# A change to a kernel

A Trainium2 kernel in raw Bass. Each change is traced through the code before it is run; then its result is given, and at the end why.

## The inputs

From the reference program:

~~~python
kernel_name = 'mk_flamingo_gated_d1_seqx_r4_84b567'
~~~

The reference program's inputs, by name, type and shape:

~~~text
x: float32 [32, 256, 256]
ctx_1024: float32 [32, 77, 256]
mask_BxS2_ik0: int32 [32, 77]
g_xattn: float32 [1]
g_ffn: float32 [1]
L0_xattn_Wq: float32 [256, 256]
L0_xattn_bq: float32 [256]
L0_xattn_Wk: float32 [256, 256]
L0_xattn_bk: float32 [256]
L0_xattn_Wv: float32 [256, 256]
L0_xattn_bv: float32 [256]
L0_xattn_Wfc: float32 [256, 256]
L0_xattn_bfc: float32 [256]
L0_ffn_gate_kernel: float32 [256, 8]
L0_ffn_w0_kernel: float32 [8, 256, 512]
L0_ffn_w1_kernel: float32 [8, 256, 512]
L0_ffn_wo_kernel: float32 [8, 512, 256]
~~~

## The kernel

This version passes the check below. Parts that the changes do not touch are left out, as marked.

~~~python
from contextlib import ExitStack
import concourse.bass as bass
from concourse import mybir
F32 = mybir.dt.float32
BF16 = mybir.dt.bfloat16
F32R = mybir.dt.float32r
I32 = mybir.dt.int32
U32 = mybir.dt.uint32
ALU = mybir.AluOpType
ACT = mybir.ActivationFunctionType
AX_X = mybir.AxisListType.X
P = 128
EPS = 1e-5
MASKED = -1e10
TOP_K = 2
ROW = 2
def flamingo_gated_layer(nc, x, ctx_in, mask, g_xattn, g_ffn, Wq, bq, Wk, bk, Wv, bv, Wfc, bfc,
                         gate_kernel, w0, w1, wo, out):
    B, S, D = x.shape
    K2 = ctx_in.shape[1]
    HD = 16
    H = D // HD
    QT = S // P
    NT = B * QT
    DC = D // P
    E, _, F = w0.shape
    FC = F // P
    scale = float(HD) ** -0.5
    assert QT == 2 and DC == 2 and B % 4 == 0
    HB = 512 // K2
    HC = P // HD
    S_BANKS = [(n, h, min(HB, H - h)) for n, h in enumerate(range(0, H, HB))]
# ... lines 33 to 36 left out
    HK = H * K2
    CH = -(-HK // P)
# ... lines 39 to 49 left out
    NQ = E * DC
    QW = 2 * F + FC // DC * D
    FR = QW // F
    assert FR == 3 and FC // DC * D == F and NQ == B // 2
    EARLY = 2 * DC
    split_w = nc.dram_tensor("split_weights", [NQ, P, 2 * QW], F32, kind="Internal").ap()
    with ExitStack() as ctx, ExitStack() as attention:
        memory = ctx
        def sb(name, shape, dt=F32):
            return memory.enter_context(nc.sbuf_tensor(name, shape, dt))
        def ps(name, shape, dt=F32):
            return ctx.enter_context(nc.psum_tensor(name, shape, dt))
        def sem(name):
            return ctx.enter_context(nc.semaphore(name))
        ident = sb("ident", [P, P])
        table_i = sb("table_i", [1, 2 * MOE_T], I32)
        texp_i, tblk_i = table_i[:, 0:MOE_T], table_i[:, MOE_T:2 * MOE_T]
        et = sb("et", [P, 2, RW])
        hs = sb("hs", [P, F])
        ey = sb("ey", [P, 2, D])
        eid = sb("eid", [P, 4], I32)
        ewt = sb("ewt", [P, 4])
# ... lines 72 to 81 stand in the diff
        gates = sb("gates", [P, 2])
        tanhg = sb("tanhg", [P, 2])
        upper = sb("upper", [P, P], BF16)
        ones = sb("ones", [P, P], BF16)
        valid = sb("valid", [P, B * K2], BF16)
        masked = sb("masked", [P, B * K2], BF16)
        own_i = sb("own_i", [P, HC], I32)
        own_f = sb("own_f", [P, HC])
        own_lt = sb("own_lt", [P, HC])
        own = sb("own", [P, HC])
        pick_key = sb("pick_key", [K2, 3 * K2], BF16)
        head_i = sb("head_i", [P, CH, H], I32)
        head_f = sb("head_f", [P, CH, H])
        head_lt = sb("head_lt", [P, CH, H])
        head_of = sb("head_of", [P, CH, 3])
        token_id = sb("token_id", [P, NT])
        token_i = sb("token_i", [P, NT], I32)
        expert_i = sb("expert_i", [P, 2, E], I32)
        expert_f = sb("expert_f", [P, 2, E])
# ... lines 101 to 104 left out
        pad_i = sb("pad_i", [P, 1], I32)
# ... lines 106 to 120 left out
        prob = sb("prob", [P, 2, CH * P])
# ... lines 122 to 156 left out
        slot = sb("slot", [P, 4, TOP_K], I32)
        base_i = sb("base_i", [P, E], I32)
        cnt_i = sb("cnt_i", [P, E], I32)
        nt_i = sb("nt_i", [P, E], I32)
        nt_f = sb("nt_f", [P, E])
        past = sb("past", [P, 2, 2, E])
        found = sb("found", [P, 2, 2])
# ... lines 164 to 171 stand in the diff
        banks4 = ps("banks4", [P, 4, 512])
        psS, psK, psY = banks4[:, 0:3], banks4[:, 3], banks4[:, 3, D:2 * D]
        psT = ps("psT", [P, 512])
# ... lines 175 to 186 stand in the diff
        k_ps, k_sb, q_ps, q_sb, v_ps, v_sb = (sem(n) for n in ("k_ps", "k_sb", "q_ps", "q_sb", "v_ps", "v_sb"))
        q_lo, k_raw, k_hi = sem("q_lo"), sem("k_raw"), sem("k_hi")
        half_done = sem("half_done")
        neg1_done, neg2_done = sem("neg1_done"), sem("neg2_done")
        v_nat, v_part, v_rest = sem("v_nat"), sem("v_part"), sem("v_rest")
        s_ps, s_max, s_sub, p_done = sem("s_ps"), sem("s_max"), sem("s_sub"), sem("p_done")
        s_neg, s_heads = sem("s_neg"), sem("s_heads")
        t_ps, t_sb, o_ps, o_rec, o_sb = sem("t_ps"), sem("t_sb"), sem("o_ps"), sem("o_rec"), sem("o_sb")
        oT_ps, oT_sb, y_ps, x1_done = sem("oT_ps"), sem("oT_sb"), sem("y_ps"), sem("x1_done")
        stat2, mvar2, eps2, rstd2, xn2_done = sem("stat2"), sem("mvar2"), sem("eps2"), sem("rstd2"), sem("xn2_done")
        n2T_ps, n2T_sb, g_ps, r_ps = sem("n2T_ps"), sem("n2T_sb"), sem("g_ps"), sem("r_ps")
        l_cp, l_max, l_idx, l_idf, l_oh, l_any, gap_done = (
            sem(n) for n in ("l_cp", "l_max", "l_idx", "l_idf", "l_oh", "l_any", "gap_done"))
        egap_done, w_sum, w_rec, w_one, w_done = (sem(n) for n in ("egap_done", "w_sum", "w_rec", "w_one", "w_done"))
        pos_done, base_done, pick_done, slotf_done, slot_done = (
            sem(n) for n in ("pos_done", "base_done", "pick_done", "slotf_done", "slot_done"))
        row_copy, row_id = sem("row_copy"), sem("row_id")
        passed = {e.engine: sem(f"passed{n}") for n, e in enumerate((nc.sync, nc.gpsimd, nc.vector))}
        tab, tab_ps, tab_done = sem("tab"), sem("tab_ps"), sem("tab_done")
# ... lines 206 to 212 stand in the diff
        PEELED = 2
        def batches(eng, body):
            for b in range(PEELED * UNR):
                body(b, b % UNR, b // UNR)
# ... lines 217 to 222 stand in the diff
            turns = n // unroll
            assert n - turns * unroll >= 2
            for u in range(unroll):
                body(u, u, 0)
            with eng.Fori(1, turns) as it:
                for u in range(unroll):
                    body(it * unroll + u, u, it)
            for u in range(n - turns * unroll):
                body(turns * unroll + u, u, turns)
        def known(v, least):
            return not isinstance(v, int) or v >= least
        def below(v, end):
            return not isinstance(v, int) or v < end
        def after(eng, *waits):
            for done, v in waits:
                eng.wait_ge(done, v)
            if waits:
                eng.sem_inc(passed[eng.engine], 1)
        def pad_experts(eng, experts):
            eng.wait_ge(tab, 1)
# ... lines 243 to 248 stand in the diff
        block = ctx.enter_context(nc.Block())
        @block.sync
        def _(sp):
            def load_batch(b, u):
                sp.dma_start(xb[:, u], x_t[b] if isinstance(b, int) else x_t[bass.ds(b, 1)].rearrange("o p t d -> p (o t) d")).then_inc(x_in[u], 16)
                sp.dma_start(cb[:, u], ctx_in[b] if isinstance(b, int) else ctx_in[bass.ds(b, 1)].rearrange("o k d -> k (o d)")).then_inc(ctx_in_s[u], 16)
# ... lines 255 to 262 stand in the diff
            sp.wait_ge(dv_const, 2)
            for s in range(SPARE):
                t0 = (E * REGION + s) * P
                sp.dma_start(routed[t0:t0 + P, :], pad_rows[:]).then_inc(pad_out, 16)
            def load_piece(q):
                for n, w in enumerate((w0, w1)):
                    rows_ = w.rearrange("e k f -> (e k) f")
                    sp.dma_start(w_raw[:, n], rows_[bass.ds(q * P, P), :]).then_inc(raw_w, 16)
                rows_ = wo.rearrange("e k d -> (e k) d")
                src = rows_[bass.ds(q * 2 * P, 2 * P), :].rearrange("(o p) d -> p o d", o=2)
                sp.dma_start(w_raw[:, 2].rearrange("p (o d) -> p o d", o=2), src).then_inc(raw_w, 16)
            def store_piece(q):
                sp.wait_ge(w_lo, FR * (q + 1))
# ... lines 276 to 284 stand in the diff
                dst = out[i * P:(i + 1) * P, :] if isinstance(i, int) else out[bass.ds(i * P, P), :]
                sp.dma_start(dst, x1[:, slot_]).then_inc(x1_out[slot_], 16)
            def batch(b, u, n):
                if below(b, B - 2):
                    after(sp, (xn_done, QT * (b + 1)))
                    after(sp, (xg_done, QT * (b + 1)))
                    after(sp, (ctxT_ps, b + 1))
                    load_batch(b + 2, u)
# ... lines 293 to 313 stand in the diff
            for done in (*scattered, tab_done):
                sp.wait_ge(done, 32 * NT // 4 if done is not tab_done else 1)
            for done in et_in:
                sp.wait_ge(done, 16)
            sp.wait_ge(split_out, 16 * NQ)
            for q in range(EARLY, NQ):
                for part in range(2):
                    fetch_part(q, part)
        @block.gpsimd
        def _(gp):
            gp.memset(ident[:], 0.0).then_inc(iota_done, 1)
            gp.wait_ge(iota_done, 1)
            gp.affine_select(out=ident[:], in_=ident[:], compare_op=ALU.not_equal, fill=1.0, base=0,
                             pattern=[[-1, P]], channel_multiplier=1).then_inc(ident_done, 1)
            gp.iota(head_i[:], [[P, CH], [-K2, H]], base=0, channel_multiplier=1).then_inc(iota_done, 1)
            gp.iota(own_i[:], [[-HD, HC]], base=0, channel_multiplier=1).then_inc(iota_done, 1)
            gp.iota(token_i[:], [[P, NT]], base=0, channel_multiplier=1).then_inc(iota_done, 1)
            gp.iota(expert_i[:], [[0, 2], [1, E]], base=0, channel_multiplier=0).then_inc(iota_done, 1)
# ... lines 332 to 334 left out
            gp.affine_select(out=upper[:], in_=upper[:], compare_op=ALU.is_gt, fill=0.0, base=0,
                             pattern=[[1, P]], channel_multiplier=-1).then_inc(ident_done, 1)
            def rstd_1(b):
                after(gp, (mvar1, QT * (b + 1)))
                gp.tensor_scalar(ve1[:], mv1[:, :, 1], EPS, 1.0, ALU.add, ALU.mult).then_inc(eps1, 1)
                gp.tensor_scalar(neg1[:], mv1[:, :, 0], 0.0, -1.0, ALU.add, ALU.mult).then_inc(eps1, 1)
                if known(b, 1):
                    gp.wait_ge(xn_done, QT * b)
                gp.wait_ge(eps1, 2 * (b + 1))
                gp.tensor_tensor(rs1[:], ve1[:], half_neg[:], ALU.pow).then_inc(neg1_done, 1)
                gp.wait_ge(neg1_done, b + 1)
                gp.tensor_tensor(shift1[:], neg1[:], rs1[:], ALU.mult).then_inc(rstd1, 1)
            def spread_keys(b, u):
                after(gp, *([(s_ps, QT * (b - 1))] if known(b, 2) else []))
                gp.tensor_copy(mrow[:, u], masked[:, bass.ds(b * K2, K2)]).then_inc(mrow_done, 1)
                gp.wait_ge(k_sb, b + 1)
                for a, c in ((a, c) for a in range(2) for c in range(DC)):
                    gp.tensor_tensor(kbd[:, u, a, c], kT2[:, a, c].bitcast(F32).rearrange("p (o k) -> p o k", o=1).to_broadcast([P, HC, K2]),
                                     own[:].rearrange("p (h o) -> p h o", o=1).to_broadcast([P, HC, K2]), ALU.mult).then_inc(kbd_done, 1)
            def residual(b, u, n):
                gp.wait_ge(x_in[u], 16 * (n + 1))
                if known(b, 2):
                    gp.wait_ge(x1_done, QT * (b - 1))
                for t in range(QT):
# ... lines 359 to 367 stand in the diff
                gp.tensor_scalar(ve2[:], mv2[:, 1:2], EPS, 1.0, ALU.add, ALU.mult).then_inc(eps2, 1)
                gp.tensor_scalar(neg2[:], mv2[:, 0:1], 0.0, -1.0, ALU.add, ALU.mult).then_inc(eps2, 1)
                if known(i, 1):
                    gp.wait_ge(xn2_done, i)
# ... lines 372 to 374 left out
                gp.tensor_tensor(shift2[:], neg2[:], rs2[:], ALU.mult).then_inc(rstd2, 1)
            def number_rows(i, u4):
                after(gp, (xn2_done, i + 1))
                gp.tensor_copy(rows[:, u4, :, D], token_id[:, bass.ds(i, 1)].to_broadcast([P, TOP_K])).then_inc(row_id, 1)
            def weigh(i, u4):
                after(gp, (egap_done, i + 1))
                gp.tensor_scalar(wsum[:], egap[:], 1.0, 1.0, ALU.add, ALU.mult).then_inc(w_sum, 1)
# ... lines 382 to 384 left out
                gp.tensor_tensor(rows[:, u4, 0, D + 1:D + 2], wrec[:], tanhg[:, 1:2], ALU.mult).then_inc(w_one, 1)
                gp.wait_ge(w_one, i + 1)
                gp.tensor_tensor(rows[:, u4, 1, D + 1:D + 2], rows[:, u4, 0, D + 1:D + 2], egap[:], ALU.mult).then_inc(w_done, 1)
            def scatter(i, u4):
                after(gp, (slot_done, i + 1), (w_done, i + 1), (row_copy, i + 1), (row_id, i + 1))
                for k in range(TOP_K):
                    gp.indirect_dma_start(out=routed, out_offset=bass.IndirectOffsetOnAxis(ap=slot[:, u4, k:k + 1], axis=0),
                                          in_=rows[:, u4, k, :], in_offset=None).then_inc(scattered[u4], 16)
            def split_low(q, r):
                after(gp, (w_hi, FR * q + r + 1))
                gp.tensor_tensor(w_part[:, 1, r], w_raw[:, r], w_part[:, 0, r].bitcast(F32), ALU.subtract).then_inc(w_lo, 1)
            def batch(b, u, n):
                more, more2 = below(b, B - 1), below(b, B - 2)
                for t in range(QT):
# ... lines 399 to 408 left out
                    if t == 0 and more2:
                        rstd_1(b + 2)
# ... lines 411 to 419 left out
                    if u4 >= 4 - FR and not last:
                        split_low(n, u4 - (4 - FR))
            batches(gp, batch)
            rstd_2(NT - 1)
            scatter(NT - 4, 0)
            scatter(NT - 3, 1)
            number_rows(NT - 2, 2)
# ... lines 427 to 433 stand in the diff
                gp.dma_start(et[:, u % 2], routed[bass.ds(r * P, P), :]).then_inc(et_in[u % 2], 16)
            def load_rows(t, u):
                after(gp, (etT_ps, t - 1), (eid_done, 2 * (t - 1)))
                load_block(block_of(t), u)
            def add_rows(t, u):
                after(gp, (ey_done, t + 1), (eid_done, 2 * (t + 1)), *([(added, 16 * t)] if known(t, 1) else []))
                gp.indirect_dma_start(out=out, out_offset=bass.IndirectOffsetOnAxis(ap=eid[:, u:u + 1], axis=0),
                                      in_=ey[:, u % 2, :], in_offset=None, compute_op=ALU.add).then_inc(added, 16)
            gp.wait_ge(tab_done, 1)
            first = [block_of(0), block_of(1)]
            for done in x1_out:
                gp.wait_ge(done, 16 * B)
# ... lines 446 to 448 left out
            for u in range(2):
                load_block(first[u], u)
            def tile(t, u, q):
                if below(t, MOE_T - 2):
                    load_rows(t + 2, u + 2)
                if known(t, 2):
                    add_rows(t - 2, (u - 2) % 4)
            tiles(gp, tile)
            for t in range(MOE_T - 2, MOE_T):
                add_rows(t, t % 4)
# ... lines 459 to 478 stand in the diff
                    act.wait_ge(v_nat, b)
                act.copy(ctxT[:].rearrange("p c k -> p (c k)"), psK[:, 0:DC * K2]).then_inc(ctxT_sb, 1)
            def norm_1(b, u):
                act.wait_ge(rstd1, b + 1)
                if known(b, 1):
                    act.wait_ge(xT_ps, b)
                for t in range(QT):
                    act.activation(xn[:, t], xb[:, u, t], ACT.Identity, bias=shift1[:, t:t + 1], scale=rs1[:, t:t + 1]).then_inc(xn_done, 1)
            def x_evac(b):
                act.wait_ge(xT_ps, b + 1)
                act.copy(xnT[:].rearrange("p c s -> p (c s)"), psA[:]).then_inc(xT_sb, 1)
            def q_evac(b, u):
                act.wait_ge(q_ps, b + 1)
                for a in range(DC):
                    act.activation(qT[:, u, 0, a], psA[:, a * S:(a + 1) * S], ACT.Identity, bias=bias[:, 0, a:a + 1]).then_inc(q_sb, 1)
            def t_evac(i, g):
# ... lines 495 to 498 left out
                act.copy(probT[:, c0:c1].rearrange("p c q -> p (c q)"), psT[:, 0:(c1 - c0) * P]).then_inc(t_sb, 1)
            def exp_scores(i, t):
                act.wait_ge(s_neg, i + 1)
                for j, h in enumerate(range(S_FULL * HB, H)):
                    act.activation(prob[:, t, h * K2:(h + 1) * K2], psS[:, S_FULL, j * K2:(j + 1) * K2], ACT.Exp,
                                   bias=neg_mx[:, t, j:j + 1], scale=scale).then_inc(s_heads, 1)
                act.wait_ge(s_sub, i + 1)
                shifted = prob[:, t, 0:S_FULL * HB * K2]
                act.activation(shifted, shifted, ACT.Exp, scale=scale).then_inc(p_done, 1)
            def norm_2(i, t, u4, n):
# ... lines 509 to 511 left out
                act.activation(rows[:, u4, 0, 0:D], x1[:, t], ACT.Identity, bias=shift2[:], scale=rs2[:]).then_inc(xn2_done, 1)
            def n2_evac(i):
                act.wait_ge(n2T_ps, i + 1)
                act.copy(xn2T[:].rearrange("p c q -> p (c q)"), row_bank(i)[:, 0:D]).then_inc(n2T_sb, 1)
            def l_evac(i):
# ... lines 517 to 519 left out
                act.copy(logit[:], row_bank(i)[:, D:D + E]).then_inc(l_cp, 1)
# ... lines 521 to 525 left out
            def o_evac(i):
                act.wait_ge(oT_ps, i + 1)
                for c in range(DC):
                    act.activation(onT[:, c], psY[:, c * P:(c + 1) * P], ACT.Identity, bias=bias[:, 2, c:c + 1]).then_inc(oT_sb, 1)
            def split_high(q, r):
                act.wait_ge(raw_w, 16 * 3 * (q + 1))
                if known(q, 1):
                    act.wait_ge(split_out, 16 * q)
                act.copy(w_part[:, 0, r], w_raw[:, r]).then_inc(w_hi, 1)
            def copy_row(i, u4):
                act.wait_ge(xn2_done, i + 1)
                act.copy(rows[:, u4, 1, 0:D], rows[:, u4, 0, 0:D]).then_inc(row_copy, 1)
            def v_first(b):
                act.wait_ge(v_nat, b + 1)
# ... lines 540 to 549 stand in the diff
            t_evac(0, 0)
            def batch(b, u, n):
                more, more2 = below(b, B - 1), below(b, B - 2)
                for t in range(QT):
                    i = b * QT + t
# ... lines 555 to 560 left out
                    if t == 0 and more:
                        q_evac(b + 1, 1 - u)
# ... lines 563 to 574 left out
                    if u4 >= 4 - FR:
# ... lines 576 to 598 left out
            def e_evac(t, u):
                act.wait_ge(etT_ps, t + 1)
                act.copy(etT[:, u % 2, 0].rearrange("p c q -> p (c q)"), psG[:, 0:D]).then_inc(etT_hi, 1)
            def silu(t, u):
# ... lines 603 to 605 left out
                act.activation(hs[:], banks4[:, u % 2], ACT.Silu).then_inc(hs_done, 1)
            def g_evac(t):
# ... lines 608 to 610 left out
                act.copy(hgT[:, 0].rearrange("p c q -> p (c q)"), psT[:]).then_inc(hgT_hi, 1)
            def y_evac(t, u):
# ... lines 613 to 615 left out
                act.activation(ey[:, u % 2], psB[:, 0:D], ACT.Copy, scale=ewt[:, u:u + 1]).then_inc(ey_done, 1)
            e_evac(0, 0)
            def tile(t, u, q):
# ... lines 619 to 621 left out
                if below(t, MOE_T - 1):
# ... lines 623 to 629 left out
        def _(dve):
            dve.memset(half_neg[:], -0.5).then_inc(half_done, 1)
            dve.memset(pad_rows[:, 0:D], 0.0).then_inc(dv_const, 1)
            dve.memset(pad_rows[:, D + 1:D + 2], 0.0).then_inc(valid_done, 1)
            dve.memset(neg_one[:], -1.0).then_inc(valid_done, 1)
            dve.memset(ones[:], 1.0).then_inc(valid_done, 1)
            dve.memset(share[:], 1.0 / P).then_inc(valid_done, 1)
            dve.memset(one_e[:], 1.0).then_inc(valid_done, 1)
            def stats_1(b, u, n):
                dve.wait_ge(x_in[u], 16 * (n + 1))
                if known(b, 1):
                    dve.wait_ge(rstd1, b)
                for t in range(QT):
                    dve.bn_stats(st1[:, t], xb[:, u, t]).then_inc(stat1, 1)
                after(dve, (stat1, QT * (b + 1)))
# ... lines 645 to 683 stand in the diff
                dve.wait_ge(q_sb, DC * (b + 1))
                for a in range(DC):
                    biased_low(qT[:, u, 1, a], psA[:, a * S:(a + 1) * S], bias[:, 0, a:a + 1], qT[:, u, 0, a]).then_inc(q_lo, 1)
            def k_evac(b):
# ... lines 688 to 690 left out
                for a in range(DC):
                    dve.scalar_tensor_tensor(out=kT[:, a], in0=psK[:, a * K2:(a + 1) * K2], scalar=bias[:, 1, a:a + 1],
                                             in1=valid[:, bass.ds(b * K2, K2)], op0=ALU.add, op1=ALU.mult).then_inc(k_raw, 1)
            def k_split(b, part):
                dve.wait_ge(k_raw, DC * (b + 1))
                if part == 0:
                    dve.tensor_copy(kT2[:, 0], kT[:]).then_inc(k_hi, 1)
                else:
                    dve.wait_ge(k_hi, b + 1)
                    dve.tensor_tensor(kT2[:, 1], kT[:], kT2[:, 0].bitcast(F32), ALU.subtract).then_inc(k_sb, 1)
            def v_split(b, part):
                if part == 0:
                    dve.wait_ge(v_part, 3 * b + 1)
                    dve.tensor_tensor(vrest[:], psA[0:K2, 0:D], vparts[:, 0], ALU.subtract).then_inc(v_rest, 1)
                elif part == 1:
                    dve.wait_ge(v_rest, b + 1)
                    dve.tensor_copy(vparts[:, 1], vrest[:]).then_inc(v_part, 1)
                else:
                    dve.wait_ge(v_part, 3 * b + 2)
                    dve.tensor_tensor(vparts[:, 2], vrest[:], vparts[:, 1], ALU.subtract).then_inc(v_part, 1)
            def v_evac(b, u):
                dve.wait_ge(v_ps, b + 1)
                dve.tensor_tensor(vbd[:, u, :, :, 0:HD].rearrange("p c h d -> p (c h) d"),
                                  psA[:, 0:CH * 3 * HD].rearrange("p (n d) -> p n d", d=HD),
                                  head_of[:].rearrange("p c (h o) -> p (c h) o", o=1).to_broadcast([P, CH * 3, HD]), ALU.mult).then_inc(v_sb, 1)
# ... lines 716 to 722 left out
            def s_negate(i, t):
                dve.wait_ge(s_max, 2 * (i + 1))
                dve.tensor_scalar(neg_mx[:, t], mx[:, t, S_FULL * HB:H], -scale, None, ALU.mult).then_inc(s_neg, 1)
            def s_shift(i, t):
                sv, h0, n, k = S_PARTS[0]
                dve.tensor_tensor(prob[:, t, h0 * K2:(h0 + n * k) * K2].rearrange("p (n h k) -> p n h k", n=n, k=K2), sv,
                                  mx[:, t, h0:h0 + n * k].rearrange("p (n h o) -> p n h o", n=n, o=1).to_broadcast([P, n, k, K2]),
                                  ALU.subtract).then_inc(s_sub, 1)
            def o_norm(i):
# ... lines 732 to 735 left out
                dve.tensor_tensor(on[:].rearrange("p (h d) -> p h d", d=HD), ov[:, :, 0:HD],
                                  rden[:].rearrange("p (h o) -> p h o", o=1).to_broadcast([P, H, HD]), ALU.mult).then_inc(o_sb, 1)
            def residual_1(i, u, t, b):
# ... lines 739 to 744 left out
                dve.scalar_tensor_tensor(out=x1[:, t], in0=psY, scalar=tanhg[:, 0:1], in1=xg[:, u, t], op0=ALU.mult, op1=ALU.add).then_inc(x1_done, 1)
# ... lines 746 to 749 left out
            def choose(i):
# ... lines 751 to 756 left out
                dve.tensor_tensor(gap[:], top[:, 1:2], top[:, 0:1], ALU.subtract).then_inc(gap_done, 1)
# ... lines 758 to 760 left out
                dve.tensor_tensor(chosen[:], expert_f[:], topf[:].rearrange("p (k o) -> p k o", o=1).to_broadcast([P, TOP_K, E]), ALU.is_equal).then_inc(l_oh, 1)
                dve.wait_ge(l_oh, i + 1)
                dve.tensor_tensor(chosen_any[:], chosen[:, 0], chosen[:, 1], ALU.add).then_inc(l_any, 1)
            def free_rows(i, part):
                if part == 0:
# ... lines 766 to 770 left out
            def place(i, u4):
                dve.tensor_tensor(picked[:], chosen[:], pos[:].rearrange("p (o e) -> p o e", o=1).to_broadcast([P, TOP_K, E]), ALU.mult).then_inc(pick_done, 1)
                dve.wait_ge(pick_done, i + 1)
                dve.tensor_reduce(slotf[:], picked[:], AX_X, ALU.add).then_inc(slotf_done, 1)
                dve.wait_ge(slotf_done, i + 1)
                dve.tensor_copy(slot[:, u4], slotf[:]).then_inc(slot_done, 1)
                dve.wait_ge(base_done, i + 1)
            k_evac(0)
# ... lines 779 to 791 stand in the diff
            def batch(b, u, n):
                more, more2 = below(b, B - 1), below(b, B - 2)
                for t in range(QT):
                    i = b * QT + t
# ... lines 796 to 825 left out
                    if t == 0 and more2:
                        stats_1(b + 2, u, n + 1)
                    o_norm(i)
                    if t == 1 and more:
                        v_evac(b + 1, 1 - u)
# ... lines 831 to 836 left out
            def weigh(i, u4):
                dve.wait_ge(egap_done, i + 1)
                dve.wait_ge(w_done, i)
                dve.tensor_scalar(wsum[:], egap[:], 1.0, 1.0, ALU.add, ALU.mult).then_inc(w_sum, 1)
# ... lines 841 to 843 left out
                dve.tensor_tensor(rows[:, u4, 0, D + 1:D + 2], wrec[:], tanhg[:, 1:2], ALU.mult).then_inc(w_one, 1)
                dve.wait_ge(w_one, i + 1)
                dve.tensor_tensor(rows[:, u4, 1, D + 1:D + 2], rows[:, u4, 0, D + 1:D + 2], egap[:], ALU.mult).then_inc(w_done, 1)
            batches(dve, batch)
# ... lines 848 to 853 stand in the diff
            free_rows(NT - 2, 0)
            free_rows(NT - 2, 1)
            place(NT - 2, 2)
            weigh(NT - 2, 2)
# ... lines 858 to 863 left out
            dve.scalar_tensor_tensor(out=cnt_i[:], in0=base[:], scalar=float(P - 1), in1=region0[:], op0=ALU.add, op1=ALU.subtract).then_inc(tab, 1)
# ... lines 865 to 869 left out
            dve.tensor_tensor_scan(tend[:], one_e[:], nt_f[:], 0.0, ALU.mult, ALU.add).then_inc(tab, 1)
            dve.tensor_scalar(skip[:], nt_f[:], -1.0, float(REGION), ALU.mult, ALU.add).then_inc(tab, 1)
            dve.wait_ge(tab, 6)
            dve.tensor_tensor(past[:, 0], token_id[:, 0:2].rearrange("p (t o) -> p t o", o=1).to_broadcast([P, 2, E]),
                              tend[:].rearrange("p (o e) -> p o e", o=1).to_broadcast([P, 2, E]), ALU.is_ge).then_inc(tab, 1)
            dve.wait_ge(tab, 7)
            dve.tensor_tensor(past[:, 1], past[:, 0], skip[:].rearrange("p (o e) -> p o e", o=1).to_broadcast([P, 2, E]), ALU.mult).then_inc(tab, 1)
# ... lines 877 to 883 left out
            def glu(t, u):
                dve.wait_ge(h1_ps, t + 1)
                dve.wait_ge(hs_done, t + 1)
                dve.tensor_tensor(hs[:], banks4[:, 2 + u % 2], hs[:], ALU.mult).then_inc(hg_done, 1)
            def g_low(t):
                dve.wait_ge(hgT_hi, t + 1)
                dve.tensor_tensor(hgT[:, 1].rearrange("p c q -> p (c q)"), psT[:], hgT[:, 0].rearrange("p c q -> p (c q)").bitcast(F32),
                                  ALU.subtract).then_inc(hgT_lo, 1)
            def e_low(t, u):
                dve.wait_ge(etT_hi, t + 1)
                dve.tensor_tensor(etT[:, u % 2, 1].rearrange("p c q -> p (c q)"), psG[:, 0:D],
                                  etT[:, u % 2, 0].rearrange("p c q -> p (c q)").bitcast(F32), ALU.subtract).then_inc(etT_lo, 1)
# ... lines 896 to 900 left out
            def tile(t, u, q):
                if known(t, 1):
                    g_low(t - 1)
                if below(t, MOE_T - 1):
                    e_low(t + 1, (u + 1) % 4)
                glu(t, u)
            tiles(dve, tile)
            g_low(MOE_T - 1)
# ... lines 909 to 920 stand in the diff
                if known(b, 1):
                    pe.wait_ge(k_raw, DC * b)
                for c in range(DC):
                    m = pe.transpose(psK[:, c * K2:(c + 1) * K2], cb[:, u, c * P:(c + 1) * P], ident[0:K2, 0:K2])
                m.then_inc(ctxT_ps, 1)
            def keys(b):
                pe.wait_ge(ctxT_sb, b + 1)
                for a in range(2):
                    for c in range(DC):
                        m = pe.matmul(psK[:, a * K2:(a + 1) * K2], wT["wk"][:, c, a * P:(a + 1) * P], ctxT[:, c], start=(c == 0), stop=(c == DC - 1))
                m.then_inc(k_ps, 1)
            def x_T(b):
# ... lines 933 to 935 left out
                for c in range(DC):
                    for t in range(QT):
                        m = pe.transpose(psA[:, c * S + t * P:c * S + (t + 1) * P], xn[:, t, c * P:(c + 1) * P], ident[:])
                m.then_inc(xT_ps, 1)
            def queries(b, a):
                pe.wait_ge(xT_sb, b + 1)
                for c in range(DC):
                    m = pe.matmul(psA[:, a * S:(a + 1) * S], wT["wq"][:, c, a * P:(a + 1) * P], xnT[:, c], start=(c == 0), stop=(c == DC - 1))
# ... lines 944 to 958 left out
            def scores(i, u, t, b):
                pe.wait_ge(q_lo, DC * (b + 1))
                pe.wait_ge(kbd_done, 2 * DC * (b + 1))
                pe.wait_ge(mrow_done, b + 1)
                if known(i, 1):
                    pe.wait_ge(s_sub, i)
                    pe.wait_ge(s_heads, (H - S_FULL * HB) * i)
                for n, h, k in S_BANKS:
                    pe.matmul(psS[:, n, 0:k * K2], share[:], mrow[:, u].rearrange("p (o k) -> p o k", o=1).to_broadcast([P, k, K2]),
                              start=True, stop=False, skip_group_check=True)
                for (q_part, k_part), (n, c, h0, h1) in ((part, piece) for part in PARTS for piece in S_PIECES):
                    first = S_BANKS[n][1]
                    m = pe.matmul(psS[:, n, (h0 - first) * K2:(h1 - first) * K2], qT[:, u, q_part, c, t * P:(t + 1) * P],
                                  kbd[:, u, k_part, c, h0 - c * HC:h1 - c * HC].rearrange("p h k -> p (h k)"),
                                  start=False, stop=True, skip_group_check=True)
                m.then_inc(s_ps, 1)
# ... lines 975 to 995 left out
            def o_T(i):
# ... lines 997 to 999 left out
                for c in range(DC):
                    m = pe.transpose(psY[:, c * P:(c + 1) * P], on[:, c * P:(c + 1) * P], ident[:])
                m.then_inc(oT_ps, 1)
            def project(i):
                pe.wait_ge(oT_sb, DC * (i + 1))
                for c in range(DC):
                    m = pe.matmul(psY, onT[:, c], wT["wfc"][:, c], start=(c == 0), stop=(c == DC - 1))
                m.then_inc(y_ps, 1)
            def n2_T(i, u4):
                pe.wait_ge(xn2_done, i + 1)
                if known(i, 1) and below(i, NT - 2):
                    pe.wait_ge(base_done, i)
                for c in range(DC):
                    m = pe.transpose(row_bank(i)[:, c * P:(c + 1) * P], rows[:, u4, 0, c * P:(c + 1) * P], ident[:])
# ... lines 1014 to 1016 left out
                for c in range(DC):
                    m = pe.matmul(row_bank(i)[:, D:D + E], xn2T[:, c], gate_sb[:, c], start=(c == 0), stop=(c == DC - 1))
                m.then_inc(g_ps, 1)
            def rank(i):
# ... lines 1021 to 1038 stand in the diff
            scores(1, 0, 1, 0)
            def batch(b, u, n):
                more, more2 = below(b, B - 1), below(b, B - 2)
                for t in range(QT):
                    i = b * QT + t
# ... lines 1044 to 1136 left out
            def expert_with_weights(t):
                e = pe.value_load(texp_i[0:1, bass.ds(t, 1)], min_val=0, max_val=E - 1)
                pe.wait_ge(w_in, (e + 1) * (DC * 2 * 16))
# ... lines 1140 to 1173 left out
def kernel(**inputs):
# ... lines 1175 to 1184 left out
    B, S, D = inputs["x"].shape
# ... lines 1186 to 1189 left out
~~~

## The check

Each version is built for the chip and then run in the instruction-level simulator with its race detector on. The run must end, and the outputs must be finite and agree with the reference within bounds. A version can fail by a data race, a semaphore race, a deadlock, NaN or inf, wrong values, a read of memory that it has not written, or a refusal by the build. The simulator fills memory that was never written with NaN and refuses most reads of bytes that still belong to an earlier tile.

## Change 1, to the kernel above

~~~diff
--- before.py
+++ after.py
@@ -72,10 +72,13 @@
         etT = sb("etT", [P, 2, 2, DC, P], F32R)
         hgT = sb("hgT", [P, 2, FC, P], F32R)
         memory = attention
-        sb("early_weights", [P, EARLY * 2 * QW])
+        early = sb("early_weights", [P, EARLY * 2 * QW])
+        raw = early[:, 0:4 * DC * D].rearrange("p (n c d) -> p n c d", n=4, c=DC)
+        mask_sb = early[:, 4 * DC * D:4 * DC * D + B * K2].bitcast(I32)
         w_raw = sb("w_raw", [P, FR, F])
         w_part = sb("w_part", [P, 2, FR, F], F32R)
-        wT = {n: sb(f"{n}T", [P, DC, D]) for n in ("wk", "wq", "wv", "wfc")}
+        W_NAMES = ("wk", "wq", "wv", "wfc")
+        wT = {n: sb(f"{n}T", [P, DC, D]) for n in W_NAMES}
         gate_sb = sb("gate_sb", [P, DC, E])
         bias = sb("bias", [P, 3, DC])
         bfc_rows = sb("bfc_rows", [P, D])
@@ -164,8 +167,6 @@
         one_e = sb("one_e", [P, E])
         tend = sb("tend", [P, E])
         skip = sb("skip", [P, E])
-        raw = sb("raw", [P, 4, DC, D])
-        mask_sb = prob[:].rearrange("p t n -> p (t n)").bitcast(I32)[:, 0:B * K2]
         attention.close()
         memory = ctx
         w_all = sb("w_all", [P, NQ, 2, FR, F], F32R)
@@ -175,12 +176,13 @@
         psG = ps("psG", [P, 512])
         psA = ps("psA", [P, 512])
         psB = ps("psB", [P, 512])
-        raw_in, const_in, mask_in, gates_in = sem("raw_in"), sem("const_in"), sem("mask_in"), sem("gates_in")
+        raw_in, const_in, bfc_in, gates_in = [sem(f"raw_in{n}") for n in range(4)], sem("const_in"), sem("bfc_in"), sem("gates_in")
+        mask_in, wq_sb = [sem("mask_in0"), sem("mask_in1")], sem("wq_sb")
         raw_w, w_lo, w_hi, split_out, w_in = sem("raw_w"), sem("w_lo"), sem("w_hi"), sem("split_out"), sem("w_in")
         gate_in, x_in, ctx_in_s = sem("gate_in"), [sem("x_in0"), sem("x_in1")], [sem("ctx_in0"), sem("ctx_in1")]
         x1_out, pad_out, scattered = [sem("x1_out0"), sem("x1_out1")], sem("pad_out"), [sem(f"scattered{j}") for j in range(4)]
         iota_done, ident_done, dv_const = sem("iota_done"), sem("ident_done"), sem("dv_const")
-        wT_ps, wT_sb, tanh_done, valid_done = sem("wT_ps"), sem("wT_sb"), sem("tanh_done"), sem("valid_done")
+        wT_ps, wT_sb, tanh_done, valid_done = [sem(f"wT_ps{n}") for n in range(4)], sem("wT_sb"), sem("tanh_done"), sem("valid_done")
         stat1, mvar1, eps1, rstd1, xn_done = sem("stat1"), sem("mvar1"), sem("eps1"), sem("rstd1"), sem("xn_done")
         xg_done, kbd_done, mrow_done = sem("xg_done"), sem("kbd_done"), sem("mrow_done")
         ctxT_ps, ctxT_sb, xT_ps, xT_sb = sem("ctxT_ps"), sem("ctxT_sb"), sem("xT_ps"), sem("xT_sb")
@@ -206,7 +208,8 @@
         et_in, etT_ps, etT_hi, etT_lo, h0_ps, h1_ps = [sem("et_in0"), sem("et_in1")], sem("etT_ps"), sem("etT_hi"), sem("etT_lo"), sem("h0_ps"), sem("h1_ps")
         hs_done, hg_done, hgT_ps, hgT_hi, hgT_lo, ey_ps, ey_done, eid_done, added = (
             sem(n) for n in ("hs_done", "hg_done", "hgT_ps", "hgT_hi", "hgT_lo", "ey_ps", "ey_done", "eid_done", "added"))
-        CONST_LOADS = 1 + 3 * 2
+        CONST_LOADS = 3 * 2
+        FIRST = 2 * K2
         N_IOTA = 7
         UNR = 2
         LOOPS = B // UNR
@@ -217,6 +220,19 @@
             with eng.Fori(PEELED, LOOPS - 1) as it:
                 for u in range(UNR):
                     body(it * UNR + u, u, it)
+            for u in range(UNR):
+                body(B - UNR + u, u, LOOPS - 1)
+        def batches_with_fetch(eng, body, fetch):
+            first = LOOPS - 1 - EARLY
+            for b in range(PEELED * UNR):
+                body(b, b % UNR, b // UNR)
+            with eng.Fori(PEELED, first) as it:
+                for u in range(UNR):
+                    body(it * UNR + u, u, it)
+            with eng.Fori(first, LOOPS - 1) as it:
+                for u in range(UNR):
+                    body(it * UNR + u, u, it)
+                    fetch(it - first, u)
             for u in range(UNR):
                 body(B - UNR + u, u, LOOPS - 1)
         def tiles(eng, body, n=MOE_T, unroll=4):
@@ -243,6 +259,7 @@
             for e in experts:
                 r = eng.value_load(base_i[0:1, e:e + 1], min_val=e * REGION * P, max_val=e * REGION * P + NT * P)
                 eng.dma_start(routed[bass.ds(r, P), :], pad_rows[:]).then_inc(pad_out, 16)
+        mask_row = mask.rearrange("b k -> (b k)").rearrange("(o n) -> o n", o=1)
         def row_bank(i):
             own_bank = isinstance(i, int) and i >= NT - 2
             return banks4[:, i - (NT - 2)] if own_bank else psG
@@ -255,8 +272,9 @@
             sp.dma_start(xb[:, 0], x_t[0]).then_inc(x_in[0], 16)
             sp.dma_start(cb[:, 0], ctx_in[0]).then_inc(ctx_in_s[0], 16)
             for n, w in enumerate((Wk, Wq, Wv, Wfc)):
-                sp.dma_start(raw[:, n], w.rearrange("(c p) d -> p c d", p=P)).then_inc(raw_in, 16)
+                sp.dma_start(raw[:, n], w.rearrange("(c p) d -> p c d", p=P)).then_inc(raw_in[n], 16)
             load_batch(1, 1)
+            sp.dma_start(mask_sb[:, FIRST:B * K2], mask_row[:, FIRST:B * K2].to_broadcast([P, B * K2 - FIRST])).then_inc(mask_in[1], 16)
             sp.dma_start(gate_sb[:], gate_kernel.rearrange("(c p) e -> p c e", p=P)).then_inc(gate_in, 16)
             sp.wait_ge(dv_const, 1)
             sp.dma_start(out[NT * P:NT * P + P, :], pad_rows[:, 0:D]).then_inc(pad_out, 16)
@@ -276,9 +294,13 @@
                 dst = split_w[q] if isinstance(q, int) else split_w[bass.ds(q, 1)].rearrange("o p n -> p (o n)")
                 sp.dma_start(dst, w_part[:].rearrange("p s r f -> p (s r f)").bitcast(F32)).then_inc(split_out, 16)
             def fetch_part(q, part):
-                if q or part:
+                if q != EARLY or part:
                     sp.wait_ge(w_in, 16 * (2 * q + part))
                 sp.dma_start(w_all[:, q, part].rearrange("p r f -> p (r f)").bitcast(F32), split_w[q][:, part * QW:(part + 1) * QW]).then_inc(w_in, 16)
+            def fetch_early(q, part):
+                sp.wait_ge(split_out, 16 * EARLY)
+                sp.dma_start(w_all[:, bass.ds(q, 1), part].rearrange("p o r f -> p (o r f)").bitcast(F32),
+                             split_w[bass.ds(q, 1)].rearrange("o p n -> p (o n)")[:, part * QW:(part + 1) * QW]).then_inc(w_in, 16)
             load_piece(0)
             def store_x1(i, slot_):
                 sp.wait_ge(x1_done, i + 1)
@@ -293,21 +315,13 @@
                 if u == 0 and known(n, 1):
                     store_piece(n - 1)
                     load_piece(n)
-                early = not below(b, B - UNR)
                 if known(b, 1):
                     store_x1(b * QT - 1, 1)
-                if early:
-                    sp.wait_ge(split_out, 16 * (LOOPS - 1))
-                    fetch_part(u * DC, 0)
-                    fetch_part(u * DC, 1)
                 store_x1(b * QT, 0)
-                if early:
-                    fetch_part(u * DC + 1, 0)
-                    fetch_part(u * DC + 1, 1)
-            batches(sp, batch)
+            batches_with_fetch(sp, batch, fetch_early)
+            store_piece(NQ - 1)
             store_x1(NT - 1, 1)
             pad_experts(sp, range(0, E, 2))
-            store_piece(NQ - 1)
             sp.wait_ge(pad_out, 16 * (1 + E + SPARE))
             for done in x1_out:
                 sp.wait_ge(done, 16 * B)
@@ -359,9 +373,10 @@
                     gp.tensor_tensor(xg[:, u, t], xb[:, u, t], bfc_rows[:], ALU.add).then_inc(xg_done, 1)
             gp.wait_ge(half_done, 1)
             rstd_1(0)
-            rstd_1(1)
             gp.wait_ge(dv_const, 2)
             spread_keys(0, 0)
+            rstd_1(1)
+            gp.wait_ge(dv_const, 3)
             residual(0, 0, 0)
             def rstd_2(i):
                 after(gp, (mvar2, i + 1))
@@ -427,7 +442,6 @@
             number_rows(NT - 1, 3)
             scatter(NT - 2, 2)
             scatter(NT - 1, 3)
-            split_low(NQ - 1, FR - 1)
             def block_of(t):
                 return gp.value_load(tblk_i[0:1, bass.ds(t, 1)], min_val=0, max_val=E * REGION + SPARE - 1)
             def load_block(r, u):
@@ -459,20 +473,17 @@
             gp.wait_ge(added, 16 * MOE_T)
         @block.scalar
         def _(act):
-            act.dma_start(mask_sb, mask.rearrange("b k -> (b k)").rearrange("(o n) -> o n", o=1).to_broadcast([P, B * K2])).then_inc(mask_in, 16)
+            with nc.allow_non_contiguous_dma(reason="biases, one word a partition"):
+                for n, v in ((1, bk), (0, bq), (2, bv)):
+                    for a in range(DC):
+                        act.dma_start(bias[:, n, a:a + 1], v[a * P:(a + 1) * P].rearrange("(q o) -> q o", o=1)).then_inc(const_in, 16)
+            act.dma_start(mask_sb[:, 0:FIRST], mask_row[:, 0:FIRST].to_broadcast([P, FIRST])).then_inc(mask_in[0], 16)
             act.dma_start(gates[:, 0:1], gx.to_broadcast([P, 1])).then_inc(gates_in, 16)
             act.dma_start(gates[:, 1:2], gf.to_broadcast([P, 1])).then_inc(gates_in, 16)
-            act.dma_start(bfc_rows[:], bfc.rearrange("(o d) -> o d", o=1).to_broadcast([P, D])).then_inc(const_in, 16)
-            with nc.allow_non_contiguous_dma(reason="biases, one word a partition"):
-                for n, v in enumerate((bq, bk, bv)):
-                    for a in range(DC):
-                        act.dma_start(bias[:, n, a:a + 1], v[a * P:(a + 1) * P].rearrange("(q o) -> q o", o=1)).then_inc(const_in, 16)
-            act.wait_ge(gates_in, 32)
-            act.activation(tanhg[:], gates[:], ACT.Tanh).then_inc(tanh_done, 1)
-            for n, name in enumerate(wT):
-                act.wait_ge(wT_ps, n + 1)
-                act.copy(wT[name][:].rearrange("p c d -> p (c d)"), banks4[:, n]).then_inc(wT_sb, 1)
-            act.wait_ge(const_in, 16 * CONST_LOADS)
+            act.dma_start(bfc_rows[:], bfc.rearrange("(o d) -> o d", o=1).to_broadcast([P, D])).then_inc(bfc_in, 16)
+            def w_evac(n, bank):
+                act.wait_ge(wT_ps[n], 1)
+                act.copy(wT[W_NAMES[n]][:].rearrange("p c d -> p (c d)"), bank).then_inc(wT_sb, 1)
             def ctx_evac(b):
                 act.wait_ge(ctxT_ps, b + 1)
                 if known(b, 1):
@@ -540,10 +551,16 @@
                 act.copy(vparts[:, 0], psA[0:K2, 0:D]).then_inc(v_part, 1)
             norm_1(0, 0)
             ctx_evac(0)
+            w_evac(0, banks4[:, 0])
             x_evac(0)
+            w_evac(2, banks4[:, 2])
+            act.wait_ge(gates_in, 32)
+            act.activation(tanhg[:], gates[:], ACT.Tanh).then_inc(tanh_done, 1)
+            act.wait_ge(const_in, 16 * CONST_LOADS)
+            q_evac(0, 0)
+            w_evac(3, psB[:])
+            v_first(0)
             norm_1(1, 1)
-            q_evac(0, 0)
-            v_first(0)
             ctx_evac(1)
             exp_scores(0, 0)
             x_evac(1)
@@ -645,39 +662,46 @@
                 for t in range(QT):
                     dve.bn_aggr(mv1[:, t], st1[:, t]).then_inc(mvar1, 1)
             stats_1(0, 0, 0)
-            stats_1(1, 1, 0)
             dve.wait_ge(iota_done, N_IOTA)
+            dve.tensor_copy(head_f[:], head_i[:]).then_inc(valid_done, 1)
+            dve.tensor_copy(own_f[:], own_i[:]).then_inc(valid_done, 1)
+            dve.tensor_copy(expert_f[:], expert_i[:]).then_inc(valid_done, 1)
             dve.tensor_copy(pad_rows[:, D:D + 1], pad_i[:]).then_inc(valid_done, 1)
             dve.tensor_copy(token_id[:], token_i[:]).then_inc(valid_done, 1)
-            dve.tensor_copy(expert_f[:], expert_i[:]).then_inc(valid_done, 1)
-            dve.tensor_copy(head_f[:], head_i[:]).then_inc(valid_done, 1)
-            dve.tensor_copy(own_f[:], own_i[:]).then_inc(valid_done, 1)
             dve.wait_ge(valid_done, 10)
             dve.tensor_scalar(head_lt[:], head_f[:], K2 - 0.5, None, ALU.is_lt).then_inc(valid_done, 1)
             dve.tensor_scalar(own_lt[:], own_f[:], HD - 0.5, None, ALU.is_lt).then_inc(valid_done, 1)
             dve.tensor_scalar(region0[:], expert_f[:, 0], float(REGION * P), None, ALU.mult).then_inc(valid_done, 1)
             dve.tensor_scalar(base[:], expert_f[:, 0], float(REGION * P), None, ALU.mult).then_inc(valid_done, 1)
-            dve.wait_ge(valid_done, 14)
+            dve.memset(prob[:, :, HK:CH * P], 0.0).then_inc(valid_done, 1)
+            dve.wait_ge(valid_done, 15)
             dve.scalar_tensor_tensor(out=own[:], in0=own_f[:], scalar=-0.5, in1=own_lt[:], op0=ALU.is_gt, op1=ALU.mult).then_inc(valid_done, 1)
             dve.scalar_tensor_tensor(out=head_f[:], in0=head_f[:], scalar=-0.5, in1=head_lt[:], op0=ALU.is_gt, op1=ALU.mult).then_inc(valid_done, 1)
-            dve.wait_ge(valid_done, 16)
+            dve.wait_ge(ident_done, 2)
+            dve.tensor_copy(pick_key[:].rearrange("p (o k) -> p o k", o=3), ident[0:K2, 0:K2].rearrange("p (o k) -> p o k", o=1).to_broadcast([K2, 3, K2])).then_inc(valid_done, 1)
+            dve.wait_ge(mask_in[0], 16)
+            dve.tensor_scalar(valid[:, 0:FIRST], mask_sb[:, 0:FIRST], 0, None, ALU.not_equal).then_inc(valid_done, 1)
+            dve.tensor_scalar(masked[:, 0:FIRST], mask_sb[:, 0:FIRST], 0, MASKED / scale, ALU.is_equal, ALU.mult).then_inc(valid_done, 1)
+            dve.wait_ge(valid_done, 20)
             for c in range(CH):
                 dve.tensor_copy(head_of[:, c], head_f[:, c, first_head[c]:first_head[c] + 3]).then_inc(valid_done, 1)
-            dve.wait_ge(valid_done, 16 + CH)
+            dve.wait_ge(valid_done, 20 + CH)
             for u in range(2):
                 dve.tensor_copy(vbd[:, u, :, :, HD], head_of[:]).then_inc(valid_done, 1)
-            dve.wait_ge(mask_in, 16)
-            dve.tensor_scalar(valid[:], mask_sb, 0, None, ALU.not_equal).then_inc(valid_done, 1)
-            dve.tensor_scalar(masked[:], mask_sb, 0, MASKED / scale, ALU.is_equal, ALU.mult).then_inc(valid_done, 1)
+            dve.wait_ge(valid_done, 22 + CH)
+            dve.engine_nop().then_inc(dv_const, 1)
+            dve.wait_ge(wT_ps[1], 1)
+            dve.tensor_copy(wT["wq"][:].rearrange("p c d -> p (c d)"), banks4[:, 1]).then_inc(wq_sb, 1)
             dve.wait_ge(const_in, 16 * CONST_LOADS)
-            dve.wait_ge(tanh_done, 1)
-            dve.tensor_scalar(bfc_rows[:], bfc_rows[:], tanhg[:, 0:1], None, ALU.mult).then_inc(valid_done, 1)
-            dve.wait_ge(valid_done, 21 + CH)
-            dve.memset(prob[:, :, HK:CH * P], 0.0).then_inc(valid_done, 1)
-            dve.wait_ge(ident_done, 2)
-            dve.tensor_copy(pick_key[:].rearrange("p (o k) -> p o k", o=3), ident[0:K2, 0:K2].rearrange("p (o k) -> p o k", o=1).to_broadcast([K2, 3, K2])).then_inc(valid_done, 1)
-            dve.wait_ge(valid_done, 23 + CH)
-            dve.engine_nop().then_inc(dv_const, 1)
+            def late_constants():
+                dve.wait_ge(mask_in[1], 16)
+                dve.tensor_scalar(valid[:, FIRST:B * K2], mask_sb[:, FIRST:B * K2], 0, None, ALU.not_equal).then_inc(valid_done, 1)
+                dve.tensor_scalar(masked[:, FIRST:B * K2], mask_sb[:, FIRST:B * K2], 0, MASKED / scale, ALU.is_equal, ALU.mult).then_inc(valid_done, 1)
+                dve.wait_ge(bfc_in, 16)
+                dve.wait_ge(tanh_done, 1)
+                dve.tensor_scalar(bfc_rows[:], bfc_rows[:], tanhg[:, 0:1], None, ALU.mult).then_inc(valid_done, 1)
+                dve.wait_ge(valid_done, 26 + CH)
+                dve.engine_nop().then_inc(dv_const, 1)
             def biased_low(dst, ps_part, bias_part, high):
                 return dve.scalar_tensor_tensor(out=dst, in0=ps_part, scalar=bias_part, in1=high.bitcast(F32), op0=ALU.add, op1=ALU.subtract)
             def q_low(b, u):
@@ -779,13 +803,15 @@
             k_split(0, 0)
             k_split(0, 1)
             q_low(0, 0)
+            stats_1(1, 1, 0)
             for part in range(3):
                 v_split(0, part)
-            v_evac(0, 0)
+            late_constants()
             for part in range(2):
                 s_largest(0, 0, part)
             s_negate(0, 0)
             s_shift(0, 0)
+            v_evac(0, 0)
             k_evac(1)
             k_split(1, 0)
             k_split(1, 1)
@@ -848,6 +874,9 @@
             residual_1(NT - 1, 1, 1, B - 1)
             free_rows(NT - 3, 0)
             free_rows(NT - 3, 1)
+            dve.wait_ge(w_hi, FR * NQ)
+            dve.wait_ge(w_lo, FR * NQ - 1)
+            dve.tensor_tensor(w_part[:, 1, FR - 1], w_raw[:, FR - 1], w_part[:, 0, FR - 1].bitcast(F32), ALU.subtract).then_inc(w_lo, 1)
             place(NT - 3, 1)
             weigh(NT - 3, 1)
             choose(NT - 2)
@@ -909,12 +938,12 @@
         @block.tensor
         def _(pe):
             pe.wait_ge(ident_done, 2)
-            pe.wait_ge(raw_in, 16 * 4)
-            for n in range(4):
+            def w_T(n, bank):
+                pe.wait_ge(raw_in[n], 16)
                 for c in range(DC):
                     for o in range(DC):
-                        m = pe.transpose(banks4[:, n, (c * DC + o) * P:(c * DC + o + 1) * P], raw[:, n, o, c * P:(c + 1) * P], ident[:])
-                m.then_inc(wT_ps, 1)
+                        m = pe.transpose(bank[:, (c * DC + o) * P:(c * DC + o + 1) * P], raw[:, n, o, c * P:(c + 1) * P], ident[:])
+                m.then_inc(wT_ps[n], 1)
             PARTS = ((0, 0), (0, 1), (1, 0))
             def ctx_T(b, u, n):
                 pe.wait_ge(ctx_in_s[u], 16 * (n + 1))
@@ -1021,18 +1050,25 @@
                 pe.wait_ge(l_any, i + 1)
                 pe.matmul(row_bank(i)[:, D + E:D + 2 * E], upper[:], chosen_any[:], start=True, stop=True)
                 pe.matmul(row_bank(i)[:, D + 2 * E:D + 3 * E], ones[:], chosen_any[:], start=True, stop=True).then_inc(r_ps, 1)
-            pe.wait_ge(wT_sb, 4)
             ctx_T(0, 0, 0)
+            w_T(0, banks4[:, 0])
             x_T(0)
+            w_T(1, banks4[:, 1])
+            w_T(2, banks4[:, 2])
+            pe.wait_ge(wT_sb, 1)
             keys(0)
+            pe.wait_ge(wq_sb, 1)
             queries(0, 0)
             queries(0, 1)
+            w_T(3, psB)
+            pe.wait_ge(wT_sb, 2)
             values(0)
             pe.wait_ge(dv_const, 2)
-            pe.wait_ge(gate_in, 16)
+            scores(0, 0, 0, 0)
             flatten_values(0)
             ctx_T(1, 1, 0)
-            scores(0, 0, 0, 0)
+            pe.wait_ge(gate_in, 16)
+            pe.wait_ge(wT_sb, 3)
             keys(1)
             x_T(1)
             prob_T(0, 0, 0)
~~~

### Trace

1. Inventory, in diff order.
 - `early`, `raw` and `mask_sb` become views of the `early_weights` region. `W_NAMES` is introduced.
 - The old separate `raw` and the `prob` alias for the mask go away.
 - Semaphores: `raw_in[4]`, `bfc_in`, `mask_in[2]`, `wq_sb`, `wT_ps[4]`.
 - `CONST_LOADS` becomes 6 and `FIRST = 2 * K2`.
 - `batches_with_fetch` and `mask_row` are added.
 - SP: `raw_in[n]`, late mask load, `fetch_part` condition, `fetch_early`, new batch tail, `store_piece(NQ - 1)` earlier.
 - GpSimd: `spread_keys(0, 0)` earlier, a wait for `dv_const` 3, last `split_low` removed.
 - ScalarE: new load order, `w_evac`, new start order.
 - VectorE: constants reordered, `late_constants`, `wq` evacuation, `stats_1(1, 1, 0)` and `v_evac` moved, last low split added.
 - TensorE: `w_T`, new start order.

2. Views. `raw` takes words 0 to `4 * DC * D` = 2048 (D = 256, DC = 2), and `mask_sb` takes `B * K2` words after it. The region has `EARLY * 2 * QW` words, with QW = 3F. No views overlap each other. `w_all` covers the region later, so its writer is examined in step 8.

3. ScalarE and TensorE start. `w_T(0)` waits for `raw_in[0]` and writes bank 0; `w_T(1)` and `w_T(2)` write banks 1 and 2; `w_T(3, psB)` writes psB. Can `keys(0)` overwrite bank 3 before `ctx_evac(0)` has read it? `keys` begins with `pe.wait_ge(ctxT_sb, b + 1)`, so no. It also has `wT_sb` 1 for Wk. `queries` waits for `wq_sb` 1 and `xT_sb` 1. `values(0)` follows `wT_sb` 2, whose order on ScalarE is Wk, then Wv. `scores(0, 0, 0, 0)` writes banks 0 to 2; their readers were counted by `wT_sb` 2 and `wq_sb` 1. Wfc is third, and TensorE waits for `wT_sb` 3. These counts agree.

4. Constant loads. `const_in` receives 3 * 2 = 6 loads of 16, total 96, equal to `16 * CONST_LOADS`. `bfc_in` receives 16. Each mask part has its own semaphore, so neither can stand in for the other.

5. VectorE `valid_done`, counted from zero. The opening memsets of `pad_rows[:, D + 1:D + 2]`, `neg_one`, `ones`, `share` and `one_e` give 5. The memset of `half_neg` goes to `half_done`, and the memset of `pad_rows[:, 0:D]` goes to `dv_const`. Five copies (`head_f`, `own_f`, `expert_f`, `pad_rows`, `token_id`) give 10, and `dve.wait_ge(valid_done, 10)` is met. `head_lt`, `own_lt`, `region0`, `base` and the `prob` memset give 15; that wait is met. `own` and `head_f` give 17, `pick_key` 18, and the first parts of `valid` and `masked` 20; the wait for 20 is met. The `head_of` copies give 20 + CH and the two `vbd` copies give 22 + CH; those waits are met. `engine_nop` takes `dv_const` to 2.

6. Does `late_constants` reach its own wait? It adds `valid[:, FIRST:B * K2]` (23 + CH), `masked[:, FIRST:B * K2]` (24 + CH), and `bfc_rows` (25 + CH). Then comes `dve.wait_ge(valid_done, 26 + CH)`. The value is one short.
 Might another increment exist? The old program calibrates this count: 10, 14, 16, 16 + CH, two `vbd` to 18 + CH, `valid` and `masked` to 20 + CH, `bfc_rows` to 21 + CH, met by its wait for 21 + CH; then `prob` and `pick_key` to 23 + CH, met by its wait for 23 + CH. The change splits two writes into four and changes nothing else in number: 23 + 2 = 25, plus CH. All other printed increments of this semaphore are the ones counted. The wait for 26 + CH therefore has no increment to meet it.

7. What stops with it. VectorE stays inside `late_constants`, before `s_largest(0, 0, part)`, `s_negate` and `s_shift`. `dv_const` stays at 2, so GpSimd stops at `gp.wait_ge(dv_const, 3)` before `residual(0, 0, 0)`. ScalarE's `exp_scores(0, 0)` waits for `s_neg` 1, which never comes. SP's `batch` waits for `xg_done`, which `residual` alone would raise. No engine past this point can release VectorE. Could the simulator report something earlier? The prologue accesses in step 3 are ordered, and `spread_keys(0, 0)` follows `dv_const` 2 with `masked` and `own` written by then, its slice of `masked` lying inside `FIRST`.

8. The fetch loops. `first = LOOPS - 1 - EARLY`, and LOOPS = NQ, so the second loop has four trips: q = 0 to 3, parts 0 and 1, eight DMAs. The wait `16 * EARLY` on `split_out` is closed for data: `split_high(q)` waits for `split_out` 16 * q, so the stores are serial and 64 means pieces 0 to 3. The writes over `raw` come long after `w_T(3)`, chained through `w_evac(3)` and `xn_done` of `norm_1(1, 1)`.
 Is `w_in` serial? `fetch_early` has no wait on `w_in`, and `fetch_part(EARLY, 0)` skips its wait, so up to nine DMAs share the semaphore while the expert's wait is `(e + 1) * (DC * 2 * 16)`, 64 for e = 0. The Trainium skill's DMA page says completion is not FIFO on an issuing engine, and that DMAs in flight on one semaphore can fill each other's counts. That is a possible semaphore race, but it lies in the last loops and the expert phase, which step 7 keeps out of reach.

9. Last low split. VectorE waits for `w_hi` FR * NQ and `w_lo` FR * NQ - 1 and adds the final one, replacing GpSimd's removed call. SP's `store_piece(NQ - 1)` waits for FR * NQ = 3NQ. The count is whole.

10. Weighing. The short count in `late_constants` is met on every schedule and in the prologue, before the first batch. The unserialised `w_in` fetches would matter only later. The forecast is that the run stops with VectorE waiting for `valid_done` at 26 + CH while it stands at 25 + CH.

Verdict before the run: it deadlocks (chance of passing: 3 in 100).

### Result

The version deadlocked.

~~~text
DeadlockException: Deadlock detected!
simulate(): machine quiescent with 39 timeline(s) still parked — deadlock:
  core 0 I-1705: parked on SemWait { wait: SyncWait { sync_type: semaphore, id: 168, ant_name: Some("s_neg"), wait_mode: sem_ge_imm, wait_value: Some(1), wait_reg: None }, receive_overhead_ns: 8 }
  core 0 I-2686: parked on SemWait { wait: SyncWait { sync_type: semaphore, id: 136, ant_name: Some("valid_done"), wait_mode: sem_ge_imm, wait_value: Some(36), wait_reg: None }, receive_overhead_ns: 7 }
[cut]
~~~

## Trying a fix

Step 6 found it: the message's `valid_done` wait for 36 is `26 + CH` with CH = 10, likely, while increments end at `25 + CH`; the `s_neg` wait for 1 follows. The count needs lowering. Step 8's `w_in` fetches also get back the serial waits that the change dropped.

~~~diff
--- before.py
+++ after.py
@@ -295,9 +295,9 @@
                 sp.dma_start(dst, w_part[:].rearrange("p s r f -> p (s r f)").bitcast(F32)).then_inc(split_out, 16)
             def fetch_part(q, part):
-                if q != EARLY or part:
-                    sp.wait_ge(w_in, 16 * (2 * q + part))
+                sp.wait_ge(w_in, 16 * (2 * q + part))
                 sp.dma_start(w_all[:, q, part].rearrange("p r f -> p (r f)").bitcast(F32), split_w[q][:, part * QW:(part + 1) * QW]).then_inc(w_in, 16)
             def fetch_early(q, part):
                 sp.wait_ge(split_out, 16 * EARLY)
+                sp.wait_ge(w_in, 16 * (2 * q + part))
                 sp.dma_start(w_all[:, bass.ds(q, 1), part].rearrange("p o r f -> p (o r f)").bitcast(F32),
                              split_w[bass.ds(q, 1)].rearrange("o p n -> p (o n)")[:, part * QW:(part + 1) * QW]).then_inc(w_in, 16)
@@ -701,5 +701,5 @@
                 dve.wait_ge(tanh_done, 1)
                 dve.tensor_scalar(bfc_rows[:], bfc_rows[:], tanhg[:, 0:1], None, ALU.mult).then_inc(valid_done, 1)
-                dve.wait_ge(valid_done, 26 + CH)
+                dve.wait_ge(valid_done, 25 + CH)
                 dve.engine_nop().then_inc(dv_const, 1)
             def biased_low(dst, ps_part, bias_part, high):
~~~

The wait for `25 + CH` counts every constant write, so `dv_const` reaches 3 and VectorE goes on to `s_negate`. Each fetch now waits for all earlier `w_in` increments; the first waits for zero, and EARLY pieces give 128 before the late ones. The remaining risk is a fault in the reordered prologue or left-out lines, or a refusal of the wait's loop expression. A pass is likely. Chance of passing: 80 in 100.

The patched version passed the check.

The run confirms that lowering the `valid_done` wait ends the deadlock; the patched version was not run on a chip. The forecast's "counts every constant write" is false: `half_neg` is counted on `half_done` and `pad_rows[:, 0:D]` on `dv_const`. The `w_in` waits were not tested alone, so the run does not prove them. They give up the overlap of fetches.

## Why change 1 failed

The deciding rule comes from the code: a `wait_ge` above the total of all increments is never met. The earlier kernel was protected because its last wait asked for exactly the total, 23 + CH. A chip would be harmed too, since the Trainium skill's page on debugging hangs lists unsatisfiable semaphore waits as a cause of kernel hangs. This was not run on a chip.

The trace in hindsight. The forecast was right. Steps 6 and 7 decided it and hold. Step 6 rests on the printed increments of `valid_done`, and the result agrees with them. Step 8's second doubt, several `w_in` fetches in flight at once, was not shown by any run. The patched version serialises those fetches, so its pass does not tell whether the check would have objected to them, and the lines before the expert phase are partly left out.

To carry over. When a change splits or moves operations that increment one shared counting semaphore, recount the increments for each absolute wait and check that its threshold does not exceed the number that can arrive while the wait is still blocked.
